# A change to a kernel

A Trainium2 kernel in raw Bass. Each change is traced through the code before it is run; then its result is given, and at the end why.

## The inputs

From the reference program:

~~~python
kernel_name = 'mk_flamingo_gated_d2_seqx_r8_8fa4c2'
~~~

The reference program's inputs, by name, type and shape:

~~~text
x: float32 [4, 256, 128]
ctx_1024: float32 [4, 1601, 128]
itok_BxSx64_0_2047: int32 [4, 256, 64]
g_xattn: float32 [2]
g_ffn: float32 [2]
L0_xattn_W_q: float32 [128, 128]
L0_xattn_W_kv_down: float32 [128, 128]
L0_xattn_W_kv_up: float32 [256, 128]
L0_xattn_W_out: float32 [128, 128]
L0_ffn_W1: float32 [128, 512]
L0_ffn_b1: float32 [512]
L0_ffn_quantum_phases: float32 [512]
L0_ffn_quantum_weights_real: float32 [512]
L0_ffn_quantum_weights_imag: float32 [512]
L0_ffn_W2: float32 [512, 128]
L0_ffn_b2: float32 [128]
L1_xattn_Wq: float32 [128, 1024]
L1_xattn_bq: float32 [1024]
L1_xattn_Wk: float32 [128, 1024]
L1_xattn_bk: float32 [1024]
L1_xattn_Wv: float32 [128, 1024]
L1_xattn_bv: float32 [1024]
L1_xattn_Wo: float32 [1024, 128]
L1_xattn_bo: float32 [128]
L1_xattn_ln_gamma: float32 [128]
L1_xattn_ln_beta: float32 [128]
L1_ffn_w_gate: int32 [384, 128]
L1_ffn_w_up: int32 [384, 128]
L1_ffn_w_down: int32 [128, 384]
~~~

## The kernel

This version passes the check below. Parts that the changes do not touch are left out, as marked.

~~~python
from contextlib import ExitStack
import numpy as np
import concourse.bass as bass
from concourse import mybir
F32 = mybir.dt.float32
F32R = mybir.dt.float32r
BF16 = mybir.dt.bfloat16
I32 = mybir.dt.int32
ALU = mybir.AluOpType
ACT = mybir.ActivationFunctionType
AX = mybir.AxisListType
P = 128
B, SQ, SKV = 4, 256, 1601
ROWS = B * SQ
NT = ROWS // P
QT = SQ // P
EPS = 1e-5
PI = float(np.pi)
# ... lines 19 to 30 left out
SPAD = SKV + 1
# ... lines 32 to 36 left out
PACK = 3 * P + 2
PACKO = P + 1
F0, FC0 = 512, 4
F1, FC1 = 384, 3
MAGIC = 1.5 * 2.0 ** 23
TWO_PI_HI = 6.28125
TWO_PI_LO = 2 * np.pi - 6.28125
PI_DOWN = 3.1415925
def program(nc, x, ctxT, ctx0, idx, gates, wqT, wdT, wuT, woT, w1, b1, theta, wre, wim, w2, b2,
            wqkv, wout, bo, gamma, beta, wgT, wupT, wdnT, out):
    with ExitStack() as stack:
        def sb(name, shape, dt=F32):
            return stack.enter_context(nc.sbuf_tensor(name, shape, dt))
        def sem(name):
            return stack.enter_context(nc.semaphore(name))
        early = ExitStack()
        def eb(name, shape, dt=F32):
            return early.enter_context(nc.sbuf_tensor(name, shape, dt))
        X = sb("X", [P, NT, P])
        XN = sb("XN", [P, NT, P])
        XNT = sb("XNT", [P, ROWS])
        stats = sb("stats", [P, NT, 6])
        mv = sb("mv", [P, NT, 2])
        std = sb("std", [P, NT])
        rstd = sb("rstd", [P, NT])
        ident = sb("ident", [P, P])
        identb = sb("identb", [P, P], BF16)
        gate = sb("gate", [P, 4])
        graw = sb("graw", [P, 4])
        flag = sb("flag", [1, 1], I32)
# ... lines 67 to 73 stand in the diff
        wf = sb("wf", [P, 2 * F1 + FC1 * P])
        Y = sb("Y", [P, NT, P])
        rowv = sb("rowv", [P, 3, P])
        w0 = eb("w0", [P, 5, P])
        C0 = eb("C0", [P, B, KEYS0])
        CKV = eb("CKV", [P, B * KEYS0])
        K0T = eb("K0T", [P, B * KEYS0])
        V0 = eb("V0", [P, B * KT0, P])
        Q0T = eb("Q0T", [P, ROWS])
        headmask = eb("headmask", [P, H0])
        QM = eb("QM", [P, 2, H0, P])
        iota_i = eb("iota_i", [P, KEYS0], I32)
        iota = eb("iota", [P, KEYS0], BF16)
        idxi = eb("idxi", [P, NT, PICK], I32)
        idxf = eb("idxf", [P, NT, PICK])
# ... lines 89 to 101 left out
        O0T = eb("O0T", [P, P])
        flags = eb("flags", [P, 4])
        flagrow = eb("flagrow", [1, P])
        away = eb("away", [P, NT, PICK])
        GC = eb("GC", [P, KEYS0])
        GCKV = eb("GCKV", [P, KEYS0])
        gidx = eb("gidx", [P, PICK])
        gbest = eb("gbest", [P, 2, H0])
        gneg = eb("gneg", [P, H0])
        gshrink = eb("gshrink", [P, 2, H0])
        gpart = eb("gpart", [P, H0])
# ... lines 113 to 131 stand in the diff
        negpart = sb("negpart", [P, 2 * QT, NC])
        negmax = sb("negmax", [P, 2 * QT])
        neghi = sb("neghi", [P, 2 * QT], F32R)
        negsplit = sb("negsplit", [P, 2 * QT, 2])
        sums = sb("sums", [P, SQ])
        recip = sb("recip", [P, SQ])
        ONR = sb("ONR", [P, SQ])
        ON = sb("ON", [P, SQ])
        PS = stack.enter_context(nc.psum_tensor("PS", [P, 8, 512], F32))
        s_x, s_idx, s_w0, s_ff, s_row, s_gate, s_wi = (sem(n) for n in (
            "x_loaded", "idx_loaded", "w0_loaded", "ffn_loaded", "rows_loaded", "gates_loaded",
            "int_weights_loaded"))
        s_const0, s_const = sem("const_cleared"), sem("const_ready")
        s_iota = sem("iota_ready")
        s_tanh = sem("gates_ready")
        s_ln, s_var, s_std, s_rstd, s_xn = (sem(n) for n in (
            "ln_stats", "var_ready", "std_ready", "rstd_ready", "xn_ready"))
        s_tp, s_xnt = sem("xn_transposed"), sem("xnt_stored")
        s_x0 = sem("x_updated")
        s_pro, s_proe = sem("prologue_matmuls"), sem("prologue_stored")
        s_idxf = sem("idx_float")
        s_oh, s_cnt, s_c1, s_log, s_nv, s_mask = (sem(n) for n in (
            "onehot_ready", "counts_ready", "count1_ready", "log_ready", "never_ready", "mask_ready"))
        s_qm = sem("masked_q_ready")
        s_s0, s_t0, s_nb, s_p0, s_pt, s_pts, s_o0, s_rec, s_on0, s_ot, s_ots, s_y0 = (
            sem(n) for n in ("l0_scores", "l0_max", "l0_negmax", "l0_probs", "l0_probsT",
                             "l0_probsT_stored", "l0_out", "l0_recip", "l0_normed", "l0_outT",
                             "l0_outT_stored", "l0_proj"))
        s_range, s_rrow, s_flag = sem("pick_range"), sem("pick_range_row"), sem("flag_ready")
        (g_xl, g_go, g_qm, g_ctx, g_ckv, g_ckvs, g_kv, g_kvs, g_oh, g_cnt, g_c1, g_nv, g_log,
         g_mask, g_s, g_t, g_best, g_shr, g_p, g_pt, g_pts, g_o, g_step, g_norm, g_ot,
         g_ots, g_y, g_x) = (sem("all_" + n) for n in (
            "x_loaded", "block_started", "masked_q", "context", "ckv", "ckv_stored", "kv", "kv_stored",
# ... lines 165 to 172 stand in the diff
        s_wf = sem("int_weights_float")
        s_g, s_gs, s_ht = sem("gate_up_ready"), sem("silu_ready"), sem("h_ready")
        s_ones = sem("l1_constants")
        s_ct = sem("context_loaded")
        s_wp = [sem(f"qkv_weights_loaded{u}") for u in range(2)]
        s_wo = [sem(f"out_weights_loaded{u}") for u in range(2)]
        (s_qp, s_qh, s_ql, s_kp, s_kh, s_kl, s_vp, s_vs, s_ms, s_mr, s_nm, s_nh, s_nl, s_nt, s_nq,
         s_sc, s_pr, s_ph, s_pl, s_pv, s_pvl, s_vl, s_rc, s_nr, s_bv, s_po, s_ya) = (sem(n) for n in (
            "q_projected", "q_high", "q_low", "k_projected", "k_high", "k_low", "v_projected",
            "v_stored", "max_scores", "max_reduced", "negmax_ready", "negmax_high", "negmax_split",
# ... lines 183 to 185 left out
        s_dup = [[sem(f"k_high_twice{u}{half}") for half in range(2)] for u in range(2)]
        s_su = sem("sums_copied")
        s_yi, s_yl, s_yg = sem("y_started"), sem("y_scaled"), sem("y_normed")
        s_out = sem("out_stored")
# ... lines 190 to 193 left out
        def all_blocks(engine, before, tile_start, block, tile_end, after=lambda: None):
# ... lines 195 to 206 left out
        ALLP = AT[:, :, :].rearrange("p f n -> p (f n)").rearrange("p (h k) -> p h k", k=KEYS0)
        def ln_vector(v, k, src, dst):
            for t in range(NT):
                v.bn_stats(stats[:, t, :], src[:, t, :]).then_inc(s_ln, 1)
            v.wait_ge(s_ln, 2 * NT * k + NT)
            for t in range(NT):
                v.bn_aggr(mv[:, t, :], stats[:, t, :]).then_inc(s_ln, 1)
            v.wait_ge(s_ln, 2 * NT * (k + 1))
            v.tensor_scalar(std[:, :], mv[:, :, 1], EPS, None, ALU.add).then_inc(s_var, 1)
# ... lines 216 to 218 left out
            for t in range(NT):
                v.tensor_scalar(dst[:, t, :], src[:, t, :], mv[:, t, 0:1], rstd[:, t:t + 1],
                                ALU.subtract, ALU.mult).then_inc(s_xn, 1)
# ... lines 222 to 224 left out
        def transpose_tensor(pe, k, ln):
            pe.wait_ge(s_xn, NT * (ln + 1))
# ... lines 227 to 239 left out
        def _(sp):
# ... lines 241 to 249 left out
            sp.dma_start(W2[:, :, :], w2.rearrange("(c p) d -> p c d", p=P)).then_inc(s_ff, 16)
            for n, src in enumerate((b1, theta, wre, wim)):
                sp.dma_start(fcol[:, n, :], src).then_inc(s_ff, 16)
# ... lines 253 to 255 left out
            sp.dma_start(wi[:, 0:F1], wgT).then_inc(s_wi, 16)
            sp.dma_start(wi[:, F1:2 * F1], wupT).then_inc(s_wi, 16)
            sp.dma_start(wi[:, 2 * F1:], wdnT).then_inc(s_wi, 16)
            def reload():
                sp.wait_ge(s_x0, NT)
                sp.dma_start(X[:, :, :], x.rearrange("(t p) d -> p t d", p=P)).then_inc(g_xl, 16)
            def load_block(b, t, j, n):
                sp.wait_ge(g_go, n + 1)
                sp.dma_start(GC[:, :], ctx0[b, :, bass.ds(j * KEYS0, KEYS0)]).then_inc(g_ctx, 16)
            all_blocks(sp, reload, nothing, load_block, nothing)
# ... lines 266 to 272 stand in the diff
                sp.dma_start(WP[:, u, :], wqkv[g]).then_inc(s_wp[u], 16)
            def load_out(g, u):
                sp.dma_start(WO[:, u, :], wout[g]).then_inc(s_wo[u], 16)
            def duplicate(s, u):
                for half, (k0, k1) in enumerate(((0, CHUNK[2][0]), (CHUNK[2][0], SPAD))):
                    sp.wait_ge(s_kh, NC * s + 2 * half + 2)
                    for h in range(2):
                        sp.dma_start(KA[HD1:P, u, h, k0:k1].bitcast(F32),
                                     KA[0:HD1, u, h, k0:k1].bitcast(F32)).then_inc(s_dup[u][half], 16)
                    if half == 0:
                        sp.dma_start(QB[0:HD1, u, :, :].bitcast(F32),
                                     QA[0:HD1, u, :, :].bitcast(F32)).then_inc(s_dup[u][half], 16)
            def feed(s, g, u, last=False):
                duplicate(s, u)
                if not last:
                    if not (isinstance(s, int) and s == 0):
                        sp.wait_ge(s_vl, VG * s)
                        sp.wait_ge(s_kl, NC * s)
                        sp.wait_ge(s_ql, s)
                        met()
                    load_pair(g + 1, 1 - u)
                if not (isinstance(s, int) and s < 2):
# ... lines 295 to 303 stand in the diff
                    sp.wait_ge(s_vp, VG * s0)
                    sp.wait_ge(s_qp, s0)
                    load_batch(b)
                    sp.wait_ge(s_vl, VG * s0 - VG)
                    sp.wait_ge(s_kl, NC * s0 - NC)
                    load_pair(0, 0)
                feed(s0, 0, 0)
                feed(s0 + 1, 1, 1)
                with sp.Fori(1, PAIRS // 2 - 1) as j:
                    for u in range(2):
# ... lines 314 to 316 left out
            sp.wait_ge(s_x0, NT * 4)
# ... lines 318 to 320 left out
        def _(pool):
# ... lines 322 to 339 left out
            pool.wait_ge(s_proe, 8)
            def masked_q(t, u):
                q = Q0T[:, bass.ds(t * P, P)]
                pool.tensor_tensor(QM[:, u, :, :],
                                   q.rearrange("p (o n) -> p o n", o=1).to_broadcast([P, H0, P]),
                                   headmask[:, :].rearrange("p (h o) -> p h o", o=1)
                                   .to_broadcast([P, H0, P]), ALU.mult).then_inc(s_qm, 1)
            masked_q(0, 0)
            masked_q(1, 1)
            with pool.Fori(1, NT // 2) as j:
# ... lines 350 to 356 stand in the diff
            pool.wait_ge(s_ones, 2)
            pool.memset(VH[:, :, :, :, HD1:].bitcast(F32), 1.0).then_inc(s_ones, 1)
            pool.wait_ge(s_ones, 3)
            pool.memset(VL[:, :, :, :, HD1:].bitcast(F32), 0.0).then_inc(s_ones, 1)
            pool.wait_ge(s_ones, 4)
            pool.memset(KB[HD1:HD1 + 2, :, :, :].bitcast(F32), 1.0).then_inc(s_ones, 1)
            def low_part(i, u, kt):
                n = NK * i + kt
                pool.wait_ge(s_pr, n + 1)
                if not (isinstance(n, int) and n < 2):
# ... lines 367 to 369 left out
                pool.tensor_tensor(PL[0:m, c, :], PR[0:m, c, :], PH[0:m, c, :].bitcast(F32),
                                   ALU.subtract).then_inc(s_pl, 1)
# ... lines 372 to 380 left out
        def _(pe):
# ... lines 382 to 432 left out
            def out0(t, b, hp):
                pe.wait_ge(s_pts, 8 * t + hp + 1)
                half = hp // 4
                if hp % 4 == 0 and not (isinstance(t, int) and t + half == 0):
                    pe.wait_ge(s_on0, 2 * t + half)
# ... lines 438 to 445 left out
            def tail0(t):
                pe.wait_ge(s_on0, 2 * t + 2)
                if not (isinstance(t, int) and t == 0):
                    pe.wait_ge(s_x0, t)
# ... lines 450 to 471 left out
            with pe.Fori(0, NT // 2 - 1) as j:
                attend0(2 * j + 1, j, 1, True)
                attend0(2 * j + 2, j + 1, 0, True)
            attend0(NT - 1, B - 1, 1, False)
# ... lines 476 to 513 left out
                                             P0T[:, 0, r, kt, :], V0[:, kt, :],
                                             start=(kt == 0), stop=(kt == KT0 - 1))
                    last.then_inc(g_o, 1)
            def project(t):
                pe.wait_ge(g_norm, t + 1)
                pe.transpose(PS[:, 7, 0:P], O0[:, :, :].rearrange("p h e -> p (h e)"), ident[:, :])\
                    .then_inc(g_ot, 1)
                pe.wait_ge(g_ots, t + 1)
                pe.matmul(PS[:, 7, P:2 * P], O0T[:, :], w0[:, 4, :], start=True, stop=True)\
                    .then_inc(g_y, 1)
            all_blocks(pe, nothing, nothing, block, project)
# ... lines 525 to 544 stand in the diff
                def later(i):
                    return not (isinstance(i, int) and i <= 0)
                def q():
                    pe.wait_ge(s_wp[u], 16 * (s // 2 + 1) if isinstance(s, int) else
                               8 * (s - u) + 16)
                    if later(s):
                        pe.wait_ge(s_vl, VG * s - 1)
                    pe.matmul(PS[:, PJ[0], 0:SQ], WP[:, u, 0:P], XB[:, :], start=True, stop=True)\
                        .then_inc(s_qp, 1)
                def k(c):
                    def go():
# ... lines 556 to 564 left out
                        pe.matmul(PS[:, PJ[1 - c % 2], 0:n], WP[:, u, P:2 * P], CT[:, k0:k0 + n],
                                  start=True, stop=True).then_inc(s_kp, 1)
                    return go
                def v(g):
                    def go():
# ... lines 570 to 576 left out
                        for kt in range(4 * g, min(4 * g + 4, NK)):
                            m = TK if kt < NK - 1 else LASTK
                            last = pe.matmul(PS[0:m, PJ[g % 2], (kt % 4) * P:(kt % 4 + 1) * P],
                                             CT[:, kt * TK:kt * TK + m], WP[:, u, 2 * P:3 * P],
# ... lines 581 to 583 left out
                def m(n):
                    def go():
# ... lines 586 to 597 left out
                        pe.matmul(PS[:, MAXB[n % 2], 0:cols], QA[:, u, h, qt * P:(qt + 1) * P],
                                  KA[:, u, h, k0:k0 + cols], start=True, stop=True).then_inc(s_ms, 1)
# ... lines 600 to 607 left out
            def scores(i, u, kt):
# ... lines 609 to 616 left out
                for h in range(2):
                    o = PS[0:m, bank, h * SQ:(h + 1) * SQ]
                    pe.matmul(o, KA[:, u, h, kt * TK:kt * TK + m], QA[:, u, h, :], start=True, stop=False)
# ... lines 620 to 622 left out
            def values_high(i, u, kt, h):
# ... lines 624 to 630 left out
                o = PS[:, OB[u], h * SQ:(h + 1) * SQ]
                p = PH[0:m, (u + kt) % 2, h * SQ:(h + 1) * SQ]
                pe.matmul(o, VH[0:m, u, kt, h, :], p, start=(kt == 0 and h == 0), stop=False,
                          skip_group_check=True)
                last = pe.matmul(o, VL[0:m, u, kt, h, :], p, start=False, stop=False,
                                 skip_group_check=True)
                if h:
                    last.then_inc(s_pv, 1)
            def values_low(i, u, kt):
                pe.wait_ge(s_pl, NK * i + kt + 1)
                m = TK if kt < NK - 1 else LASTK
                for h in range(2):
                    last = pe.matmul(PS[:, OB[u], h * SQ:(h + 1) * SQ], VH[0:m, u, kt, h, :],
                                     PL[0:m, (u + kt) % 2, h * SQ:(h + 1) * SQ], start=False,
                                     stop=(kt == NK - 1), skip_group_check=True)
                last.then_inc(s_pvl, 1)
            def project_pair(i, u):
# ... lines 648 to 654 left out
                for qt in range(QT):
                    last = pe.matmul(PS[:, PJ[1], qt * P:(qt + 1) * P], ON[:, qt * P:(qt + 1) * P],
                                     WO[:, u, 0:P], start=True, stop=True)
                last.then_inc(s_po, 1)
            def step(i, u, first=False, last=False):
                after = {(n, place): [] for n in range(NK) for place in range(3)}
                if not last:
# ... lines 662 to 667 left out
                    for n, at in enumerate(MAXAT):
                        after[at].append(m(n))
                    after[NK - 2, 2].append(rows)
                    after[NK - 1, 2].append(lambda: scores(i + 1, 1 - u, 0))
                if not first:
                    after[6, 0].insert(0, lambda: project_pair(i - 1, 1 - u))
                for kt in range(NK):
                    if kt + 1 < NK:
                        scores(i, u, kt + 1)
                    for piece in after[kt, 0]:
                        piece()
                    values_high(i, u, kt, 0)
                    for piece in after[kt, 1]:
                        piece()
                    values_high(i, u, kt, 1)
                    if kt:
                        values_low(i, u, kt - 1)
                    for piece in after[kt, 2]:
# ... lines 686 to 691 stand in the diff
                k(c)()
            for g in range(VG):
                v(g)()
            for n in range(16):
                m(n)()
            rows()
            scores(0, 0, 0)
            step(0, 0, first=True)
            with pe.Fori(0, IT // 2 - 1) as j:
                step(2 * j + 1, 1)
                step(2 * j + 2, 0)
            step(IT - 1, 1, last=True)
            project_pair(IT - 1, 1)
# ... lines 705 to 710 stand in the diff
                    pe.wait_ge(s_ht, n - 1)
                pe.matmul(PS[:, n % 2, :], wf[:, c * P:(c + 1) * P], XNT[:, 512 * half:512 * half + 512],
# ... lines 713 to 727 stand in the diff
            a.activation(gate[:, :], graw[:, :], ACT.Tanh).then_inc(s_tanh, 1)
            ln_scalar(a, 0)
            transpose_scalar(a, 0)
            for n, (dst, bank) in enumerate(((CKV, 0), (CKV, 1), (K0T, 2), (K0T, 3), (V0, 4), (V0, 5),
                                             (Q0T, 0), (Q0T, 1))):
                a.wait_ge(s_pro, n + 1)
                flat = dst[:, :, :].rearrange("p t n -> p (t n)") if dst is V0 else dst[:, :]
                a.activation(flat[:, 512 * (n % 2):512 * (n % 2) + 512], PS[:, bank, :], ACT.Copy)\
                    .then_inc(s_proe, 1)
            def log_counts(t):
                a.wait_ge(s_c1, t + 1)
                a.activation(logc[:, :], count1[:, :], ACT.Ln).then_inc(s_log, 1)
            def exps0(t, u, hp):
# ... lines 741 to 746 left out
                for r in range(2):
                    h = 2 * hp + r
                    last = a.activation(P0[:, hp % 2, r, :], T0[:, hp % 2, r, :], ACT.Exp,
                                        bias=nb0[:, h:h + 1], accum_out=sum0[:, u, h:h + 1])
# ... lines 751 to 770 left out
            with a.Fori(0, NT // 2 - 1) as j:
                attend0(2 * j + 1, 1, True)
                attend0(2 * j + 2, 0, True)
            attend0(NT - 1, 1, False)
            def block(b, t, j, n):
# ... lines 776 to 785 left out
                for h in range(H0):
                    last = a.activation(ALLP[:, h, :], ALLP[:, h, :], ACT.Exp, bias=gneg[:, h:h + 1],
# ... lines 788 to 790 left out
                    a.wait_ge(g_pt, 8 * n + hp + 1)
                    if hp:
                        a.wait_ge(g_o, 8 * n + hp)
                    a.activation(P0T[:, 0, :, :, :].rearrange("p r k n -> p (r k n)"), PS[:, 1, :],
                                 ACT.Copy).then_inc(g_pts, 1)
            def turned(t):
                a.wait_ge(g_ot, t + 1)
                a.activation(O0T[:, :], PS[:, 7, 0:P], ACT.Copy).then_inc(g_ots, 1)
            all_blocks(a, nothing, nothing, block, turned)
            ln_scalar(a, 1)
# ... lines 801 to 819 stand in the diff
            def side(s, u):
                def q():
                    a.wait_ge(s_qp, s + 1)
                    for h in range(2):
                        last = a.activation(QA[0:HD1, u, h, :], PS[HD1 * h:HD1 * h + HD1, 6, 0:SQ],
                                            ACT.Identity,
                                            bias=WP[HD1 * h:HD1 * h + HD1, u, 3 * P:3 * P + 1])
                    last.then_inc(s_qh, 1)
                def k(c):
                    def go():
                        a.wait_ge(s_kp, NC * s + c + 1)
                        k0, n = CHUNK[c]
                        for h in range(2):
                            last = a.activation(KA[0:HD1, u, h, k0:k0 + n],
                                                PS[HD1 * h:HD1 * h + HD1, 7 - c % 2, 0:n],
                                                ACT.Identity,
                                                bias=WP[HD1 * h:HD1 * h + HD1, u, 3 * P + 1:3 * P + 2])
# ... lines 837 to 849 left out
            def exps(i, u, kt):
# ... lines 851 to 857 left out
                a.activation(PH[0:m, c, :], PS[0:m, 2 + c, :], ACT.Exp, scale=SCALE1).then_inc(s_ph, 1)
                a.activation(PR[0:m, c, :], PS[0:m, 2 + c, :], ACT.Exp, scale=SCALE1).then_inc(s_pr, 1)
            def add_bv(i, u):
# ... lines 861 to 864 left out
                a.activation(ON[:, :], ONR[:, :], ACT.Identity, bias=WO[:, u, P:P + 1])\
                    .then_inc(s_bv, 1)
            def step(i, u, first=False, last=False):
# ... lines 868 to 875 left out
                if not first:
                    pieces[5].append(lambda: add_bv(i - 1, 1 - u))
# ... lines 878 to 887 left out
            step(0, 0, first=True)
            with a.Fori(0, IT // 2 - 1) as j:
                step(2 * j + 1, 1)
                step(2 * j + 2, 0)
            step(IT - 1, 1, last=True)
# ... lines 893 to 896 left out
            for n in range(2 * FC1):
                a.wait_ge(s_g, n + 1)
                if n >= 2:
                    a.wait_ge(s_ht, n - 1)
                a.activation(ff[:, n % 2, 0, :], PS[:, n % 2, :], ACT.Silu).then_inc(s_gs, 1)
        @block.vector
        def _(v):
# ... lines 904 to 913 left out
            v.tensor_scalar(flags[:, 3:4], flags[:, 1:2], -1.0, KEYS0 - 1.0, ALU.mult, ALU.add)\
# ... lines 915 to 926 left out
            def count_mask(t, u):
# ... lines 928 to 931 left out
                v.tensor_scalar(never[:, :], PS[:, 6, 0:KEYS0], 0.5, NEVER, ALU.is_lt, ALU.mult)\
# ... lines 933 to 935 left out
                v.scalar_tensor_tensor(mask[:, u, :], logc[:, :], 1.0 / SCALE0, never[:, :],
                                       ALU.mult, ALU.add).then_inc(s_mask, 1)
            def max0(t, u, hp, more):
# ... lines 939 to 946 left out
                for r in range(2):
                    last = v.tensor_tensor_reduce(T0[:, hp % 2, r, :],
                                                  PS[:, hp % 2, r * KEYS0:(r + 1) * KEYS0],
                                                  mask[:, u, :], SCALE0, -3e38, ALU.add, ALU.max,
# ... lines 951 to 953 left out
                v.tensor_scalar(nb0[:, 2 * hp:2 * hp + 2], mx0[:, 2 * hp:2 * hp + 2], -1.0, None,
                                ALU.mult).then_inc(s_nb, 1)
            def norm0(t, u, half):
                v.wait_ge(s_p0, 8 * t + 4 * half + 4)
                v.reciprocal(rec0[:, 8 * half:8 * half + 8], sum0[:, u, 8 * half:8 * half + 8])\
                    .then_inc(s_rec, 1)
                v.wait_ge(s_rec, 2 * t + half + 1)
                v.wait_ge(s_o0, 8 * t + 4 * half + 4)
                if half == 0 and not (isinstance(t, int) and t == 0):
                    v.wait_ge(s_ot, t)
                own = PS[:, 4:6, :].rearrange("p b n -> p (b n)")
                own = bass.AP(own.tensor, own.offset + 64 * half, [own.ap[0], [P + HD0, 8], [1, HD0]])
                v.tensor_tensor(O0[:, 8 * half:8 * half + 8, :], own,
                                rec0[:, 8 * half:8 * half + 8].rearrange("p (h o) -> p h o", o=1)
                                .to_broadcast([P, 8, HD0]), ALU.mult).then_inc(s_on0, 1)
            def add0(t):
                v.wait_ge(s_y0, t + 1)
                xt = X[:, bass.ds(t, 1), :].rearrange("p o n -> p (o n)")
                v.scalar_tensor_tensor(xt, PS[:, 7, P:2 * P], gate[:, 0:1], xt, ALU.mult, ALU.add)\
                    .then_inc(s_x0, 1)
# ... lines 974 to 994 left out
            with v.Fori(0, NT // 2 - 1) as j:
                attend0(2 * j + 1, 1, True)
                attend0(2 * j + 2, 0, True)
            attend0(NT - 1, 1, False)
# ... lines 999 to 1004 left out
            def true_picks():
                done(v.tensor_scalar(away[:, :, :], idxf[:, :, :], 0.0, float(SKV), ALU.is_lt,
                                     ALU.mult), 5)
                done(v.tensor_tensor(idxf[:, :, :], idxf[:, :, :], away[:, :, :], ALU.add), 6)
# ... lines 1009 to 1011 left out
            def tile_start(t):
                v.tensor_tensor(QM[:, 0, :, :],
# ... lines 1014 to 1016 left out
                                .to_broadcast([P, H0, P]), ALU.mult).then_inc(g_qm, 1)
                v.tensor_scalar(gbest[:, 1, :], mx0[:, :], 0.0, -3e38, ALU.mult, ALU.add)
                v.memset(gsum[:, :], 0.0).then_inc(g_step, 1)
                v.memset(gacc[:, :, :], 0.0).then_inc(g_step, 1)
                v.tensor_scalar(gidx[:, :], idxf[:, bass.ds(t, 1), :].rearrange("p o k -> p (o k)"),
                                float(KEYS0), None, ALU.add).then_inc(g_step, 1)
            def block(b, t, j, n):
                base = t * PER_TILE + SO_FAR + TILE_STEPS + j * BLOCK_STEPS
                v.wait_ge(g_step, base)
                v.tensor_scalar(gidx[:, :], gidx[:, :], float(KEYS0), None, ALU.subtract)\
# ... lines 1027 to 1034 left out
                v.tensor_scalar(never[:, :], PS[:, 6, 0:KEYS0], 0.5, NEVER, ALU.is_lt, ALU.mult)\
# ... lines 1036 to 1038 left out
                v.scalar_tensor_tensor(mask[:, 0, :], logc[:, :], 1.0 / SCALE0, never[:, :],
                                       ALU.mult, ALU.add).then_inc(g_mask, 1)
                v.wait_ge(g_mask, n + 1)
                for hp in range(8):
                    v.wait_ge(g_s, 8 * n + hp + 1)
                    v.tensor_tensor(ALLP[:, 2 * hp:2 * hp + 2, :],
                                    PS[:, 0, :].rearrange("p (r k) -> p r k", k=KEYS0),
                                    mask[:, 0:1, :].to_broadcast([P, 2, KEYS0]), ALU.add)\
                        .then_inc(g_t, 1)
                v.wait_ge(g_t, 8 * n + 8)
                done(v.tensor_scalar(ALLP[:, :, :], ALLP[:, :, :], SCALE0, None, ALU.mult), base + 1)
                done(v.tensor_reduce(mx0[:, :], ALLP[:, :, :], AX.X, ALU.max), base + 2)
                done(v.tensor_tensor(gbest[:, 0, :], mx0[:, :], gbest[:, 1, :], ALU.max), base + 3)
                v.tensor_scalar(gneg[:, :], gbest[:, 0, :], -1.0, None, ALU.mult).then_inc(g_step, 1)
                done(v.tensor_tensor(gshrink[:, 0, :], gbest[:, 1, :], gbest[:, 0, :], ALU.subtract),
# ... lines 1054 to 1059 left out
                for half in range(2):
                    own = PS[:, 2 + 2 * half:4 + 2 * half, :].rearrange("p b n -> p (b n)")
                    own = bass.AP(own.tensor, own.offset + 64 * half,
                                  [own.ap[0], [P + HD0, 8], [1, HD0]])
                    last = v.tensor_copy(gown[:, 8 * half:8 * half + 8, :], own)
                last.then_inc(g_step, 1)
                done(v.tensor_tensor(gacc[:, :, :], gacc[:, :, :],
                                     gshrink[:, 1, :].rearrange("p (h o) -> p h o", o=1)
                                     .to_broadcast([P, H0, HD0]), ALU.mult), base + 7)
                v.tensor_tensor(gacc[:, :, :], gacc[:, :, :], gown[:, :, :], ALU.add)\
                    .then_inc(g_step, 1)
                done(v.tensor_tensor(gsum[:, :], gsum[:, :], gshrink[:, 1, :], ALU.mult), base + 9)
                v.tensor_tensor(gsum[:, :], gsum[:, :], gpart[:, :], ALU.add).then_inc(g_step, 1)
            def tile_end(t):
                base = t * PER_TILE + SO_FAR + PER_TILE
                v.wait_ge(g_step, base - 1)
                done(v.reciprocal(rec0[:, :], gsum[:, :]), base)
                v.tensor_tensor(O0[:, :, :], gacc[:, :, :],
                                rec0[:, :].rearrange("p (h o) -> p h o", o=1)
                                .to_broadcast([P, H0, HD0]), ALU.mult).then_inc(g_norm, 1)
                v.wait_ge(g_y, t + 1)
                xt = X[:, bass.ds(t, 1), :].rearrange("p o n -> p (o n)")
                v.scalar_tensor_tensor(xt, PS[:, 7, P:2 * P], gate[:, 0:1], xt, ALU.mult, ALU.add)\
                    .then_inc(g_x, 1)
            v.wait_ge(s_x0, NT)
# ... lines 1085 to 1096 stand in the diff
                chain(v.scalar_tensor_tensor(dst, tmp, -TWO_PI_HI, src, ALU.mult, ALU.add))
                chain(v.scalar_tensor_tensor(dst, tmp, -TWO_PI_LO, dst, ALU.mult, ALU.add))
            reduce_angle(trig[:, 1, :], fcol[:, 1, :], trig[:, 0, :])
            chain(v.tensor_scalar(trig[:, 3, :], trig[:, 1, :], PI / 2, None, ALU.add))
            chain(v.tensor_scalar(trig[:, 0, :], trig[:, 3, :], PI, -2 * PI, ALU.is_gt, ALU.mult))
            chain(v.tensor_tensor(trig[:, 3, :], trig[:, 3, :], trig[:, 0, :], ALU.add))
            v.tensor_scalar(trig[:, 3, :], trig[:, 3, :], PI_DOWN, -PI_DOWN, ALU.min, ALU.max)\
# ... lines 1104 to 1143 stand in the diff
                if bias:
                    v.tensor_tensor(yb[:, n, :, :], y, B2[:, :].rearrange("p (o d) -> p o d", o=1)
                                    .to_broadcast([P, 4, P]), ALU.add).then_inc(s_yb, 1)
                    v.wait_ge(s_yb, n + 1)
                    y = yb[:, n, :, :]
                xs = X[:, 4 * (n % 2):4 * (n % 2) + 4, :]
                v.scalar_tensor_tensor(xs, y, gate[:, g:g + 1], xs, ALU.mult, ALU.add)\
                    .then_inc(s_x0, 4)
            for n in range(2):
                add_ffn(n, 2, True, 2)
            v.wait_ge(s_x0, 2 * NT)
            ln_vector(v, 2, X, XN)
            v.wait_ge(s_row, 16 * 3)
# ... lines 1157 to 1164 stand in the diff
                def q():
                    v.wait_ge(s_qh, s + 1)
                    for h in range(2):
                        last = v.scalar_tensor_tensor(
                            QA[HD1:P, u, h, :], PS[HD1 * h:HD1 * h + HD1, 6, 0:SQ],
                            WP[HD1 * h:HD1 * h + HD1, u, 3 * P:3 * P + 1],
                            QA[0:HD1, u, h, :].bitcast(F32), ALU.add, ALU.subtract)
                    last.then_inc(s_ql, 1)
                def k(c):
                    def go():
                        v.wait_ge(s_kh, NC * s + c + 1)
                        k0, n = CHUNK[c]
                        for h in range(2):
                            last = v.scalar_tensor_tensor(
                                KB[0:HD1, u, h, k0:k0 + n], PS[HD1 * h:HD1 * h + HD1, 7 - c % 2, 0:n],
                                WP[HD1 * h:HD1 * h + HD1, u, 3 * P + 1:3 * P + 2],
                                KA[0:HD1, u, h, k0:k0 + n].bitcast(F32), ALU.add, ALU.subtract)
                        last.then_inc(s_kl, 1)
                    return go
                def low(g):
                    def go():
# ... lines 1186 to 1188 left out
                        v.tensor_tensor(VL[0:n, u, k0:k1, :, 0:HD1],
                                        PS[0:n, 6 + g % 2, 0:(k1 - k0) * P]
                                        .rearrange("p (k h d) -> p k h d", h=2, d=HD1),
                                        VH[0:n, u, k0:k1, :, 0:HD1].bitcast(F32), ALU.subtract)\
# ... lines 1193 to 1204 left out
                def split():
# ... lines 1206 to 1214 left out
                    v.tensor_tensor(negsplit[:, :, 1], negmax[:, :], neghi[:, :].bitcast(F32),
                                    ALU.subtract).then_inc(s_nl, 1)
                def store():
                    v.wait_ge(s_nt, s + 1)
                    for h in range(2):
                        last = v.tensor_copy(QB[HD1:HD1 + 2, u, h, :], PS[0:2, 0, h * SQ:(h + 1) * SQ])
                    last.then_inc(s_nq, 1)
                return q, k, low, m, split, store
            def copy_sums(i, u):
# ... lines 1224 to 1226 left out
                for h in range(2):
                    last = v.tensor_copy(sums[HD1 * (1 - h):HD1 * (2 - h), :],
                                         PS[HD1:P, 4 + u, h * SQ:(h + 1) * SQ])
# ... lines 1230 to 1235 left out
            def normalise(i, u):
# ... lines 1237 to 1239 left out
                for h in range(2):
                    last = v.tensor_tensor(ONR[HD1 * h:HD1 * h + HD1, :],
                                           PS[0:HD1, 4 + u, h * SQ:(h + 1) * SQ],
                                           recip[HD1 * (1 - h):HD1 * (2 - h), :], ALU.mult)
                last.then_inc(s_nr, 1)
            def add_pair(i, b):
# ... lines 1246 to 1249 left out
                v.tensor_tensor(y, y, PS[:, 7, 0:QT * P], ALU.add).then_inc(s_ya, 1)
            def step(i, u, b_prev, first=False, last=False):
                pieces = {n: [] for n in range(NK + 1)}
                if not last:
# ... lines 1254 to 1257 left out
                    for n, (kt, place) in enumerate(MAXAT):
                        pieces[kt].append(m(n))
                    for g in range(VG):
                        pieces[9 + g].append(low(g))
# ... lines 1262 to 1281 left out
            step(0, 0, 0, first=True)
            with v.Fori(0, B - 1) as b:
                with v.Fori(0, PAIRS // 2) as j:
                    step(PAIRS * b + 2 * j + 1, 1, b)
                    step(PAIRS * b + 2 * j + 2, 0, b)
            with v.Fori(0, PAIRS // 2 - 1) as j:
                step(PAIRS * (B - 1) + 2 * j + 1, 1, B - 1)
                step(PAIRS * (B - 1) + 2 * j + 2, 0, B - 1)
            step(IT - 1, 1, B - 1, last=True)
# ... lines 1291 to 1296 left out
            v.wait_ge(s_xn, 4 * NT)
            v.tensor_tensor(Y[:, :, :], Y[:, :, :], rowv[:, 1:2, :].to_broadcast([P, NT, P]),
                            ALU.mult).then_inc(s_yl, 1)
            v.wait_ge(s_yl, 1)
            v.tensor_tensor(Y[:, :, :], Y[:, :, :], rowv[:, 2:3, :].to_broadcast([P, NT, P]),
                            ALU.add).then_inc(s_yg, 1)
            v.wait_ge(s_yg, 1)
            v.scalar_tensor_tensor(X[:, :, :], Y[:, :, :], gate[:, 1:2], X[:, :, :],
                                   ALU.mult, ALU.add).then_inc(s_x0, NT)
            v.wait_ge(s_x0, 3 * NT)
            ln_vector(v, 4, X, XN)
            for n in range(2 * FC1):
                v.wait_ge(s_gs, n + 1)
                v.tensor_tensor(AT[:, n // 2, 512 * (n % 2):512 * (n % 2) + 512], ff[:, n % 2, 0, :],
                                PS[:, 2 + n % 2, :], ALU.mult).then_inc(s_ht, 1)
            for n in range(2, 4):
                add_ffn(n, 3, False, 4)
def kernel(**inputs):
# ... lines 1315 to 1319 left out
    ctxT = g["ctx_1024"].transpose(0, 2, 1)
    pair = lambda w: w.reshape(P, PAIRS, P).transpose(1, 0, 2)
    cols = lambda v: v.reshape(PAIRS, P, 1)
    arrays = {
        "x": g["x"].reshape(ROWS, P),
        "ctxT": _np.concatenate([ctxT, ctxT[:, :, -1:]], axis=2),
        "ctx0": _np.concatenate([ctxT, _np.zeros((B, P, BLOCKS * KEYS0 - SKV), ctxT.dtype)], axis=2),
# ... lines 1327 to 1330 left out
        "w1": g["L0_ffn_W1"], "b1": g["L0_ffn_b1"].reshape(FC0, P).T,
        "theta": g["L0_ffn_quantum_phases"].reshape(FC0, P).T,
        "wre": g["L0_ffn_quantum_weights_real"].reshape(FC0, P).T,
        "wim": g["L0_ffn_quantum_weights_imag"].reshape(FC0, P).T,
# ... lines 1335 to 1342 left out
        "wdnT": g["L1_ffn_w_down"].reshape(P, FC1, P).transpose(2, 1, 0).reshape(P, FC1 * P),
# ... lines 1344 to 1351 left out
    return r.results[0]["out_0"].reshape(B, SQ, P)
~~~

## The check

Each version is built for the chip and then run in the instruction-level simulator with its race detector on. The run must end, and the outputs must be finite and agree with the reference within bounds. A version can fail by a data race, a semaphore race, a deadlock, NaN or inf, wrong values, a read of memory that it has not written, or a refusal by the build. The simulator fills memory that was never written with NaN and refuses most reads of bytes that still belong to an earlier tile.

## Change 1, to the kernel above

~~~diff
--- before.py
+++ after.py
@@ -67,7 +67,7 @@
         W1 = sb("W1", [P, F0])
         W2 = sb("W2", [P, FC0, P])
         fcol = sb("fcol", [P, 4, FC0])
-        trig = sb("trig", [P, 8, FC0])
+        trig = sb("trig", [P, 9, FC0])
         B2 = sb("B2", [P, P])
         yb = sb("yb", [P, 2, 4, P])
         wi = sb("wi", [P, 2 * F1 + FC1 * P], I32)
@@ -113,19 +113,19 @@
         gsum = eb("gsum", [P, H0])
         gacc = eb("gacc", [P, H0, HD0])
         gown = eb("gown", [P, H0, HD0])
-        ff = eb("ff", [P, 2, 5, 512])
+        ff = eb("ff", [P, 3, 5, 512])
         AT = eb("AT", [P, FC0, ROWS])
         early.close()
-        CT = sb("CT", [P, SPAD])
-        XB = sb("XB", [P, SQ])
-        WP = sb("WP", [P, 2, PACK])
-        WO = sb("WO", [P, 2, PACKO])
-        KA = sb("KA", [P, 2, 2, SPAD], F32R)
         KB = sb("KB", [P, 2, 2, SPAD], F32R)
-        QA = sb("QA", [P, 2, 2, SQ], F32R)
         QB = sb("QB", [P, 2, 2, SQ], F32R)
         VH = sb("VH", [P, 2, NK, 2, P], F32R)
         VL = sb("VL", [P, 2, NK, 2, P], F32R)
+        CT = sb("CT", [P, SPAD])
+        WP = sb("WP", [P, 2, PACK])
+        XB = sb("XB", [P, SQ])
+        WO = sb("WO", [P, 2, PACKO])
+        KA = sb("KA", [P, 2, 2, SPAD], F32R)
+        QA = sb("QA", [P, 2, 2, SQ], F32R)
         PR = sb("PR", [P, 2, 2 * SQ])
         PH = sb("PH", [P, 2, 2 * SQ], F32R)
         PL = sb("PL", [P, 2, 2 * SQ], F32R)
@@ -165,8 +165,9 @@
             "onehot", "counts", "count1", "never", "log", "mask", "scores", "max", "best",
             "shrink", "probs", "probsT", "probsT_stored", "out", "vector_step",
             "normed", "outT", "outT_stored", "projected", "x_updated"))
+        s_red = sem("angle_reduced")
         s_h, s_hid, s_dv, s_sin, s_act, s_q, s_fy, s_yb = (sem(n) for n in (
-            "hidden_ready", "hidden_stored", "dve_step", "sin_ready", "act_ready", "q_ready",
+            "hidden_ready", "hidden_stored", "angle_ready", "sin_ready", "act_ready", "q_ready",
             "ffn_out", "ffn_biased"))
         s_dv2 = sem("dve_chain")
         s_th, s_ths = sem("theta_reduced"), sem("theta_sin")
@@ -266,7 +267,8 @@
             def met():
                 sp.wait_ge(s_xnt, 6)
             def load_batch(b):
-                sp.dma_start(CT[:, :], ctxT[b]).then_inc(s_ct, 16)
+                if b:
+                    sp.dma_start(CT[:, :], ctxT[b]).then_inc(s_ct, 16)
                 sp.dma_start(XB[:, :], XNT[:, bass.ds(b * SQ, SQ)]).then_inc(s_ct, 16)
                 sp.wait_ge(s_ct, 32 * (b + 1))
             def load_pair(g, u):
@@ -295,9 +297,11 @@
                     sp.wait_ge(s_po, s - 1)
                     met()
                 load_out(g, u)
+            sp.wait_ge(s_xn, 2 * NT)
+            sp.dma_start(CT[:, :], ctxT[0]).then_inc(s_ct, 16)
+            load_pair(0, 0)
             sp.wait_ge(s_xnt, 6)
             load_batch(0)
-            load_pair(0, 0)
             for b in range(B):
                 s0 = PAIRS * b
                 if b:
@@ -350,7 +354,14 @@
                 for u in range(2):
                     pool.wait_ge(s_s0, 8 * (2 * j + u - 1))
                     masked_q(2 * j + u, u)
-            pool.wait_ge(s_x0, 2 * NT)
+            pool.wait_ge(s_xn, 2 * NT)
+            for n in range(8):
+                pool.wait_ge(s_red, n + 1)
+                if n:
+                    pool.wait_ge(s_dv, n)
+                pool.tensor_scalar(ff[:, n % 3, 2, :], ff[:, n % 3, 1, :], PI_DOWN, -PI_DOWN, ALU.min,
+                                   ALU.max).then_inc(s_dv, 1)
+            pool.wait_ge(s_dv, 8)
             pool.memset(KB[HD1:, :, :, :].bitcast(F32), 0.0).then_inc(s_ones, 1)
             pool.wait_ge(s_ones, 1)
             pool.memset(QB[HD1:, :, :, :].bitcast(F32), 0.0).then_inc(s_ones, 1)
@@ -525,20 +536,26 @@
             transpose_tensor(pe, 1, 1)
             pe.wait_ge(s_xnt, 4)
             pe.wait_ge(s_ff, 16 * 7)
+            def second(n):
+                f, half = n // 2, n % 2
+                pe.wait_ge(s_act, n + 1)
+                for t in range(4 * half, 4 * half + 4):
+                    last = pe.matmul(PS[:, 2 + half, (t % 4) * P:(t % 4 + 1) * P],
+                                     AT[:, f, t * P:(t + 1) * P], W2[:, f, :],
+                                     start=(f == 0 and t % 4 == 0), stop=(f == FC0 - 1),
+                                     skip_group_check=True)
+                if f == FC0 - 1:
+                    last.then_inc(s_fy, 1)
             for n in range(8):
                 f, half = n // 2, n % 2
                 if n >= 2:
-                    pe.wait_ge(s_hid, n - 1)
+                    pe.wait_ge(s_hid, 2 * n - 2)
                 pe.matmul(PS[:, n % 2, :], W1[:, f * P:(f + 1) * P], XNT[:, 512 * half:512 * half + 512],
                           start=True, stop=True).then_inc(s_h, 1)
-            pe.wait_ge(s_act, 8)
-            for t in range(NT):
-                for f in range(FC0):
-                    last = pe.matmul(PS[:, 2 + t // 4, (t % 4) * P:(t % 4 + 1) * P],
-                                     AT[:, f, t * P:(t + 1) * P], W2[:, f, :],
-                                     start=(f == 0), stop=(f == FC0 - 1))
-                if t % 4 == 3:
-                    last.then_inc(s_fy, 1)
+                if n >= 4:
+                    second(n - 4)
+            for n in range(4, 8):
+                second(n)
             transpose_tensor(pe, 2, 2)
             MAXB, SCB, OB, PJ = (0, 1), (2, 3), (4, 5), (6, 7)
             def side(s, u):
@@ -686,6 +703,7 @@
                         piece()
                 values_low(i, u, NK - 1)
             pe.wait_ge(s_ones, 5)
+            pe.wait_ge(s_ct, 32)
             q, k, v, m, rows = side(0, 0)
             q()
             for c in range(NC):
@@ -705,6 +723,17 @@
             transpose_tensor(pe, 3, 4)
             pe.wait_ge(s_xnt, 8)
             pe.wait_ge(s_wf, 1)
+            def down(n):
+                c, half = n // 2, n % 2
+                pe.wait_ge(s_ht, n + 1)
+                for t in range(4 * half, 4 * half + 4):
+                    last = pe.matmul(PS[:, 4 + half, (t % 4) * P:(t % 4 + 1) * P],
+                                     AT[:, c, t * P:(t + 1) * P],
+                                     wf[:, 2 * F1 + c * P:2 * F1 + (c + 1) * P],
+                                     start=(c == 0 and t % 4 == 0), stop=(c == FC1 - 1),
+                                     skip_group_check=True)
+                if c == FC1 - 1:
+                    last.then_inc(s_fy, 1)
             for n in range(2 * FC1):
                 c, half = n // 2, n % 2
                 if n >= 2:
@@ -713,15 +742,10 @@
                           start=True, stop=True)
                 pe.matmul(PS[:, 2 + n % 2, :], wf[:, F1 + c * P:F1 + (c + 1) * P],
                           XNT[:, 512 * half:512 * half + 512], start=True, stop=True).then_inc(s_g, 1)
-            pe.wait_ge(s_ht, 2 * FC1)
-            for t in range(NT):
-                for c in range(FC1):
-                    last = pe.matmul(PS[:, 4 + t // 4, (t % 4) * P:(t % 4 + 1) * P],
-                                     AT[:, c, t * P:(t + 1) * P],
-                                     wf[:, 2 * F1 + c * P:2 * F1 + (c + 1) * P],
-                                     start=(c == 0), stop=(c == FC1 - 1))
-                if t % 4 == 3:
-                    last.then_inc(s_fy, 1)
+                if n >= 2:
+                    down(n - 2)
+            for n in range(2 * FC1 - 2, 2 * FC1):
+                down(n)
         @block.scalar
         def _(a):
             a.wait_ge(s_gate, 16)
@@ -801,19 +825,25 @@
             a.wait_ge(s_th, 2)
             a.activation(trig[:, 4:6, :], trig[:, 2:4, :], ACT.Sin).then_inc(s_ths, 1)
             transpose_scalar(a, 1)
-            for n in range(9):
+            a.wait_ge(s_th, 3)
+            for n in range(10):
                 if n < 8:
+                    f, u = n // 2, n % 3
                     a.wait_ge(s_h, n + 1)
-                    if n >= 2:
-                        a.wait_ge(s_act, n - 1)
-                    a.activation(ff[:, n % 2, 0, :], PS[:, n % 2, :], ACT.Identity,
-                                 bias=fcol[:, 0, n // 2:n // 2 + 1]).then_inc(s_hid, 1)
-                if n:
-                    m = n - 1
-                    a.wait_ge(s_dv, 5 * m + 5)
-                    a.activation(ff[:, m % 2, 3, :], ff[:, m % 2, 2, :], ACT.Sin).then_inc(s_sin, 1)
+                    if n >= 3:
+                        a.wait_ge(s_act, n - 2)
+                    a.activation(ff[:, u, 0, :], PS[:, n % 2, :], ACT.Identity,
+                                 bias=fcol[:, 0, f:f + 1]).then_inc(s_hid, 1)
+                    a.activation(ff[:, u, 1, :], PS[:, n % 2, :], ACT.Identity, scale=0.1,
+                                 bias=trig[:, 8, f:f + 1]).then_inc(s_hid, 1)
+                if 1 <= n < 9:
+                    a.wait_ge(s_dv, n)
+                    a.activation(ff[:, (n - 1) % 3, 3, :], ff[:, (n - 1) % 3, 2, :], ACT.Sin)\
+                        .then_inc(s_sin, 1)
+                if n >= 2:
+                    m = n - 2
                     a.wait_ge(s_q, m + 1)
-                    a.activation(AT[:, m // 2, 512 * (m % 2):512 * (m % 2) + 512], ff[:, m % 2, 4, :],
+                    a.activation(AT[:, m // 2, 512 * (m % 2):512 * (m % 2) + 512], ff[:, m % 3, 4, :],
                                  ACT.Relu).then_inc(s_act, 1)
             ln_scalar(a, 2)
             transpose_scalar(a, 2)
@@ -1085,12 +1115,11 @@
             all_blocks(v, true_picks, tile_start, block, tile_end, lambda: v.wait_ge(g_x, NT))
             ln_vector(v, 1, X, XN)
             v.wait_ge(s_ff, 16 * 7)
-            class Steps:
-                n = 0
+            links = []
             def chain(ins):
-                Steps.n += 1
+                links.append(1)
                 ins.then_inc(s_dv2, 1)
-                v.wait_ge(s_dv2, Steps.n)
+                v.wait_ge(s_dv2, len(links))
             def reduce_angle(dst, src, tmp):
                 chain(v.tensor_scalar(tmp, src, 1 / (2 * PI), MAGIC, ALU.mult, ALU.add))
                 chain(v.tensor_scalar(tmp, tmp, MAGIC, None, ALU.subtract))
@@ -1104,40 +1133,32 @@
                 .then_inc(s_th, 1)
             v.tensor_scalar(trig[:, 2, :], trig[:, 1, :], PI_DOWN, -PI_DOWN, ALU.min, ALU.max)\
                 .then_inc(s_th, 1)
+            v.scalar_tensor_tensor(trig[:, 8, :], fcol[:, 0, :], 0.1, trig[:, 1, :], ALU.mult, ALU.add)\
+                .then_inc(s_th, 1)
             v.wait_ge(s_ths, 1)
             chain(v.tensor_tensor(trig[:, 0, :], trig[:, 5, :], fcol[:, 2, :], ALU.mult))
             chain(v.tensor_tensor(trig[:, 7, :], trig[:, 4, :], fcol[:, 3, :], ALU.mult))
             chain(v.tensor_tensor(trig[:, 0, :], trig[:, 0, :], trig[:, 7, :], ALU.add))
             chain(v.tensor_tensor(trig[:, 0, :], trig[:, 0, :], fcol[:, 3, :], ALU.mult))
             chain(v.tensor_scalar(trig[:, 6, :], trig[:, 0, :], 0.1, None, ALU.mult))
-            def angle(n):
-                f, u = n // 2, n % 2
-                v.wait_ge(s_hid, n + 1)
-                hid, arg, tmp = ff[:, u, 0, :], ff[:, u, 1, :], ff[:, u, 4, :]
-                step = 5 * n
-                if n >= 2:
-                    v.wait_ge(s_act, n - 1)
-                v.tensor_scalar(arg, hid, 0.1, trig[:, 1, f:f + 1], ALU.mult, ALU.add).then_inc(s_dv, 1)
-                v.wait_ge(s_dv, step + 1)
-                v.tensor_scalar(tmp, arg, 1 / (2 * PI), MAGIC, ALU.mult, ALU.add).then_inc(s_dv, 1)
-                v.wait_ge(s_dv, step + 2)
-                chain(v.tensor_scalar(tmp, tmp, MAGIC, None, ALU.subtract))
-                v.scalar_tensor_tensor(arg, tmp, -TWO_PI_HI, arg, ALU.mult, ALU.add).then_inc(s_dv, 1)
-                v.wait_ge(s_dv, step + 3)
-                v.scalar_tensor_tensor(arg, tmp, -TWO_PI_LO, arg, ALU.mult, ALU.add).then_inc(s_dv, 1)
-                v.wait_ge(s_dv, step + 4)
-                v.tensor_scalar(ff[:, u, 2, :], arg, PI_DOWN, -PI_DOWN, ALU.min, ALU.max)\
-                    .then_inc(s_dv, 1)
             for n in range(9):
                 if n < 8:
-                    angle(n)
+                    v.wait_ge(s_hid, 2 * n + 2)
+                    arg, tmp = ff[:, n % 3, 1, :], ff[:, n % 3, 4, :]
+                    chain(v.tensor_scalar(tmp, arg, 1 / (2 * PI), MAGIC, ALU.mult, ALU.add))
+                    chain(v.tensor_scalar(tmp, tmp, MAGIC, None, ALU.subtract))
+                    chain(v.scalar_tensor_tensor(arg, tmp, -TWO_PI_HI, arg, ALU.mult, ALU.add))
+                    v.scalar_tensor_tensor(arg, tmp, -TWO_PI_LO, arg, ALU.mult, ALU.add)\
+                        .then_inc(s_red, 1)
                 if n:
                     m = n - 1
+                    v.wait_ge(s_red, m + 1)
                     v.wait_ge(s_sin, m + 1)
-                    v.wait_ge(s_dv, 5 * m + 5)
-                    v.scalar_tensor_tensor(ff[:, m % 2, 4, :], ff[:, m % 2, 3, :],
-                                           trig[:, 6, m // 2:m // 2 + 1], ff[:, m % 2, 0, :],
+                    v.scalar_tensor_tensor(ff[:, m % 3, 4, :], ff[:, m % 3, 3, :],
+                                           trig[:, 6, m // 2:m // 2 + 1], ff[:, m % 3, 0, :],
                                            ALU.mult, ALU.add).then_inc(s_q, 1)
+            v.wait_ge(s_wi, 16 * 3)
+            v.tensor_scalar(wf[:, :], wi[:, :], 1.0 / 127.0, None, ALU.mult).then_inc(s_wf, 1)
             def add_ffn(n, g, bias, base):
                 y = PS[:, base + n % 2, :].rearrange("p (t d) -> p t d", d=P)
                 v.wait_ge(s_fy, n + 1)
@@ -1157,8 +1178,6 @@
             v.wait_ge(s_xn, 3 * NT)
             v.tensor_tensor(Y[:, :, :], XN[:, :, :], rowv[:, 0:1, :].to_broadcast([P, NT, P]), ALU.add)\
                 .then_inc(s_yi, 1)
-            v.wait_ge(s_wi, 16 * 3)
-            v.tensor_scalar(wf[:, :], wi[:, :], 1.0 / 127.0, None, ALU.mult).then_inc(s_wf, 1)
             v.wait_ge(s_ones, 5)
             v.wait_ge(s_yi, 1)
             def side(s, u):
~~~

### Trace

1. Hunks in diff order.
 - `trig` grows from 8 to 9 rows.
 - `ff` grows from 2 to 3 slots. The late buffers are reordered to KB, QB, VH, VL, CT, WP, XB, WO, KA, QA.
 - Semaphore `s_red` is added and `s_dv` is renamed.
 - SP: `load_batch` skips CT for b=0. CT and `load_pair(0, 0)` are issued after `s_xn` 16.
 - Pool: the wait `s_x0` 2*NT becomes `s_xn` 2*NT. Eight clamps into `ff[.., 2]` on `s_dv` come before the memsets.
 - PE: `second(n)` interleaves the FFN-0 output matmuls on banks 2 and 3. The `s_hid` threshold changes and a wait `s_ct` 32 is added. `down(n)` does the same for FFN 1 on banks 4 and 5.
 - Scalar: two Identity activations per n, Sin one step behind, Relu two behind.
 - Vector: a list counter, `trig[:, 8]`, a shorter angle chain on `s_dv2`, slots modulo 3, and the `wf` conversion moved up.

2. `trig[:, 8, :]` is written by the third `s_th` increment from `trig[:, 1, :]` and `fcol`. The source row was closed by `chain` inside `reduce_angle`. Scalar runs `a.wait_ge(s_th, 3)` before using it as bias. All three increments come from Vector in order. The new argument is 0.1*h + (0.1*b + theta), the same value as 0.1*(h+b) + theta.

3. Scalar and PE, first trips. PE h0 and h1 need no wait. Scalar n=0 raises `s_hid` to 2, and n=1 raises it to 4. PE n=2 waits `s_hid` 2 and overwrites bank 0, whose two reads (tile 0) are increments 1 and 2. PE n=7 waits 12, so tiles 0 to 5 have been read and bank 1 (tile 5) is free. Both increments come from one FIFO engine, so the counts name definite reads.

4. Can the four-engine ring lock? Scalar n=1 waits `s_dv` 1, which needs `s_red` 1, which needs `s_hid` 2: met. Scalar n=2 waits `s_q` 1. Vector n=1 gives that after `s_hid` 4 and `s_sin` 1, both raised in Scalar n=1. Middle, n=5: Scalar waits `s_h` 6 (PE needs `s_hid` 8, from Scalar n=3), `s_act` 3 (from its own n=4), `s_dv` 5 and `s_q` 4. Vector n=4 gives `s_q` 4 after `s_sin` 4, from Scalar n=4. PE runs `second(0)` at n=4 on `s_act` 1, met at Scalar n=2. `second(1)` at n=5 needs `s_act` 2, from Scalar n=3. Last: Scalar n=8 waits `s_dv` 8. Scalar n=9 waits `s_q` 8, given by Vector n=8 after `s_sin` 8. No cycle.

5. Slot reuse in `ff`. Tile 3 takes slot 0 after `a.wait_ge(s_act, 1)`. Relu 0 follows q 0 (which read rows 0 and 3), q 0 follows Sin 0 (row 2), and Sin 0 follows the Pool clamp (row 1). Pool's row 2 write for tile 3 waits `s_red` 4, which follows `s_hid` 8, issued after that same Relu. Vector's tmp in row 4 for tile 3 also follows `s_hid` 8, hence Relu 0. The q write to row 4 overwrites tmp, whose last reader raises `s_red`: `v.wait_ge(s_red, m + 1)` closes the same-engine hazard.

6. Vector chain. `chain` waits for each link, so arg and tmp are complete before each read. The fourth op is not waited through `chain`, but Pool waits `s_red` n+1. `trig[:, 6, :]` is closed by `chain`. The Pool clamp reads and writes SBUF float32, so GPSIMD is within its reach.

7. PSUM in `second`. For bank 2, `start` is true only at f=0, t=0, the first matmul there. By the Trainium skill's PSUM page that clears the bits of the whole bank, and later start=False matmuls overwrite disjoint columns while the bits are clear. At f=1..3 all columns have bits set and accumulate. Bank 3 starts at t=4 likewise, since 4 % 4 is 0. The loops reach (f=3, half 0) and then (f=3, half 1), so `s_fy` is 1 and then 2, as `add_ffn` expects. Vector reads bank 2 while PE may write bank 3: different banks.

8. `down`: c runs 0..2 and banks 4 and 5 get one start each. `s_ht` n+1 guards AT. `s_fy` reaches 3 at n=4 and 4 at n=5, matching `add_ffn(2)` and `add_ffn(3)`. Gate matmul n still waits `s_ht` n-1 before bank reuse. Attention's use of banks 4 and 5 ended before `s_x0` 3*NT, on which the last LN and its transpose depend.

9. SP. `b` is a Python integer. The first `s_ct` increments come from CT and XB, 32 in total, and only the full 32 is awaited. WP can now arrive before XB, so `s_wp` no longer implies XB. PE's new `pe.wait_ge(s_ct, 32)` before `q()` closes that. For b>=1, `load_pair` still follows the `s_ct` wait.

10. Overlay. Are early tiles still live under the buffers now written sooner? `s_xn` 16 follows the layer-0 updates, so w0, C0, QM and the attention tiles are dead. ff and AT are live. Late offsets, taking NK=13 from 1602 columns of 128: KB 25632, QB 4096, VH 26624, VL 26624, so CT starts at 82976. CT ends at 89384 and WP at about 92,500. XB, WO, KA and QA follow. They are written after `s_xnt` 6 or later, which follows LN 2 and both `s_fy`, so nothing reads AT or ff then.

11. Start of ff. Bank slices give KEYS0=256, KT0=2, H0=16, HD0=8. Printed tiles: w0 2560, five tiles of 4096, headmask 64, QM 16384, iota_i 1024, iota 512, in all 41024. Those after the gap add about 4.5 KB. Lines 89 to 101 hold T0, P0, P0T, mask, the counts, O0 and the onehot tiles. The first of these come to about 18 KB, so ff starts near 64 KB plus the onehot and PICK-sized tiles. Those sizes are in lines left out. A start at or beyond about 92,500 is enough for safety. Bfloat16 onehot tiles of PICK*256 elements, double-buffered, would reach it for PICK near 32. The total cannot be formed. The new order puts exactly the buffers written early lowest and XB after WP, consistent with such a layout, and no printed line contradicts it.

12. Memset neighbours. Pool's memsets follow `s_dv` 8 and touch KB, QB, VH and VL only, offsets below 82976, on dead tiles if ff lies above. `s_ones` still reaches 5 before PE and Vector proceed. The final phase reuses ff and AT after all attention work, through `s_x0` 3*NT.

13. `wf` is written once, after `s_wi` 48. PE reads it after `s_wf` 1. It is a persistent tile, so the move is harmless.

14. Weighing: ring, slots, PSUM bits and counts all close. The riskiest access is the early CT and WP DMA beside live ff and AT. `sp.wait_ge(s_xn, 2 * NT)` closes it for the dead tiles, while its disjointness from ff rests on unprinted sizes. If that failed, a data race would be met first. The forecast is a pass, with that reservation.

Verdict before the run: it passes the check (chance of passing: 75 in 100).

### Result

The version passed the check.

## Why change 1 passed

A near version failed with a data race:

~~~text
RaceCondition: Serialization hazard (Pool instruction with Q7 core 4 writing SBUF partitions 64-79 then Pool instruction with Q7 core 0 writing SBUF partitions 64-79): the earlier instruction is Pool instruction #29 and engine Pool is only synchronized with Pool instructions through #27 when the current instruction issues; two Q7 cores both reading, or both writing, the same 16 SBUF partitions at the same time can corrupt data and hang the Pool engine (seen on trn2 hardware). Make the Pool engine wait for the earlier instruction's completion before it issues the current one.
Earlier instruction:
[cut]
~~~

From that version to this one:

~~~diff
--- before.py
+++ after.py
@@ -358,6 +358,9 @@
             for n in range(8):
                 pool.wait_ge(s_red, n + 1)
+                if n:
+                    pool.wait_ge(s_dv, n)
                 pool.tensor_scalar(ff[:, n % 3, 2, :], ff[:, n % 3, 1, :], PI_DOWN, -PI_DOWN, ALU.min,
                                    ALU.max).then_inc(s_dv, 1)
+            pool.wait_ge(s_dv, 8)
             pool.memset(KB[HD1:, :, :, :].bitcast(F32), 0.0).then_inc(s_ones, 1)
             pool.wait_ge(s_ones, 1)
@@ -701,4 +704,5 @@
                 values_low(i, u, NK - 1)
             pe.wait_ge(s_ones, 5)
+            pe.wait_ge(s_ct, 32)
             q, k, v, m, rows = side(0, 0)
             q()
~~~

The likeliest place to break was the new Pool work ahead of the first memset. The clamp into `ff[:, n % 3, 2, :]` starts at partition 0, so Q7 core 4 writes partitions 64-79. `KB[HD1:, :, :, :]` starts at partition 64 (`KA[HD1:P]` mirrors `KA[0:HD1]`), so core 0 writes those partitions. The buffers differ, but the partitions are shared. The Trainium skill's GPSIMD page says consecutive Pool instructions are no barrier between cores. The rule against two cores writing the same 16 partitions comes from the message.

`pool.wait_ge(s_dv, 8)` makes the memset wait for the last clamp. The near version lacked it. It also lacked the wait inside the clamp loop, `pool.wait_ge(s_dv, n)`, but that wait reaches only clamps 0 to 6, so alone it would leave clamp 7 open against the memset. The message's #29 is likely clamp 7: `s_red` 8 needs `s_hid` 16, which Scalar raises only after its wait for `s_dv` 6. That covers clamps 0 to 5, which fits "through #27". In the kernel before the change, `pool.wait_ge(s_x0, 2 * NT)` stood before that memset, after the attention work.

The near version also lacked `pe.wait_ge(s_ct, 32)`. Weights now load before XB, so `s_wp` no longer shows that XB has landed. That fault was not reported, and no run of a version lacking only this wait is shown.

On a chip. No chip run of this version is shown, and a pass in the simulator leaves that open.

The trace in hindsight. Steps 3 to 5 closed the tile ring and slot reuse, and step 9 found the XB hazard and its closing wait. Step 12 quoted the deciding fact, "Pool's memsets follow `s_dv` 8", but used it for space overlap and left out the Q7 hazard that this wait prevents. Step 14 accordingly ranked the CT and WP DMA as riskiest. Steps 10 and 11 rested on sizes in left-out lines, and "PICK near 32" was a guess. The pass settles in the simulator the doubt whether those loads touch live `ff` or `AT`.

To carry over. When compute work is added on Pool, compare its operands' start partitions with those of the neighbouring Pool instructions; where they differ and the partitions overlap, find a wait on the earlier one's completion, even if the buffers are different.
